# A change to a kernel

A Trainium2 kernel in raw Bass. Each change is traced through the code before it is run; then its result is given, and at the end why.

## The inputs

From the reference program:

~~~python
kernel_name = 'mk_seq_preln_d1_jaxref_r4_a3904e'
_drawn_inputs = setup_inputs
def setup_inputs(seed: int=0):
    np.random.seed(seed)
    _w = jnp.asarray
    def _L0_attn_setup():
        import jax, jax.numpy as jnp
        from jax import lax
        import numpy as np
        B, S, D = (4, 512, 256)
        D_INNER, D_STATE, D_CONV = (512, 16, 4)
        def silu(v):
            return v * jax.nn.sigmoid(v)
        key = jax.random.key(seed)
        ks = jax.random.split(key, 7)
        return {'x': jax.random.normal(ks[0], (B, S, D), jnp.float32), 'w_in': jax.random.normal(ks[1], (D, 2 * D_INNER), jnp.float32) * 0.02, 'conv_w': jax.random.normal(ks[2], (D_INNER, 1, D_CONV), jnp.float32) * 0.1, 'conv_b': jax.random.normal(ks[3], (D_INNER,), jnp.float32) * 0.01, 'w_B': jax.random.normal(ks[4], (D_INNER, D_STATE), jnp.float32) * 0.02, 'w_C': jax.random.normal(ks[5], (D_STATE, D_INNER), jnp.float32) * 0.02, 'w_out': jax.random.normal(ks[6], (D_INNER, D), jnp.float32) * 0.02}
    _L0_attn_in = _L0_attn_setup()
    def _L0_ffn_setup():
        import jax, jax.numpy as jnp
        import numpy as np
        TOP_K = 2
        key = jax.random.key(seed)
        ks = jax.random.split(key, 6)
        B, S, D, E = (8, 1024, 256, 8)
        s = 1.0 / np.sqrt(D)
        return {'x': jax.random.normal(ks[0], (B, S, D), dtype=jnp.float32), 'Wr': jax.random.normal(ks[1], (D, E), dtype=jnp.float32) * s, 'br': jnp.zeros((E,), dtype=jnp.float32), 'W1': jax.random.normal(ks[2], (E, D, D), dtype=jnp.float32) * s, 'b1': jnp.zeros((E, D), dtype=jnp.float32), 'W2': jax.random.normal(ks[3], (E, D, D), dtype=jnp.float32) * s, 'b2': jnp.zeros((E, D), dtype=jnp.float32)}
    _L0_ffn_in = _L0_ffn_setup()
    _d = {'L0_attn_x': _L0_attn_in['x'], 'L0_attn_w_in': _L0_attn_in['w_in'], 'L0_attn_conv_w': _L0_attn_in['conv_w'], 'L0_attn_conv_b': _L0_attn_in['conv_b'], 'L0_attn_w_B': _L0_attn_in['w_B'], 'L0_attn_w_C': _L0_attn_in['w_C'], 'L0_attn_w_out': _L0_attn_in['w_out'], 'L0_ffn_Wr': _L0_ffn_in['Wr'], 'L0_ffn_br': _L0_ffn_in['br'], 'L0_ffn_W1': _L0_ffn_in['W1'], 'L0_ffn_b1': _L0_ffn_in['b1'], 'L0_ffn_W2': _L0_ffn_in['W2'], 'L0_ffn_b2': _L0_ffn_in['b2']}
    _x0 = _d['L0_attn_x']
    _d['L0_attn_x'] = jax.random.normal(jax.random.fold_in(jax.random.key(seed), 1), (8, 1024, 256), dtype=_x0.dtype)
    del _x0
    return _d
def setup_inputs(seed=0):
    import zlib
    import numpy as np
    out = dict(_drawn_inputs(seed))
    spreads = {'L0_ffn_br': (0.0, 0.1), 'L0_ffn_b1': (0.0, 0.8), 'L0_ffn_b2': (0.0, 2.0)}
    factors = {'L0_attn_w_in': 8.0,
     'L0_attn_conv_w': 8.0,
     'L0_attn_conv_b': 8.0,
     'L0_attn_w_B': 8.0,
     'L0_attn_w_C': 8.0,
     'L0_attn_w_out': 8.0,
     'L0_ffn_Wr': 3.65,
     'L0_ffn_W1': 3.131,
     'L0_ffn_W2': 2.772}
    for name, (base, spread) in spreads.items():
        noise = np.random.default_rng([zlib.crc32(name.encode()), seed]).standard_normal(out[name].shape)
        drawn = base * np.exp(spread * noise) if base else spread * noise
        out[name] = jnp.asarray(drawn.astype(out[name].dtype))
    for name, factor in factors.items():
        out[name] = (out[name] * factor).astype(out[name].dtype)
    return out
~~~

## The kernel

This version passes the check below. Parts that the changes do not touch are left out, as marked.

~~~python
from contextlib import ExitStack
import concourse.bass as bass
from concourse import mybir
ALU = mybir.AluOpType
ACT = mybir.ActivationFunctionType
F32 = mybir.dt.float32
F32R = mybir.dt.float32r
U32 = mybir.dt.uint32
P = 128
DECAY, GAIN = 0.9, 0.1
EPS = 1e-5
TOP_K = 2
def build_block(nc, x, w_in, conv_w, conv_b, w_B, w_C, w_out, Wr, br, W1, b1, W2, b2, out):
    B, S, D = x.shape
    DI = w_out.shape[0]
    NST = w_B.shape[1]
    TAPS = conv_w.shape[2]
    E = Wr.shape[1]
    CH = 512
    PER = S // CH
    NC = B * PER
    TT = CH // P
    KD = D // P
    JD = DI // P
    JF = TOP_K * KD
    HALO = TAPS - 1
    REP = P // (2 * NST)
# ... lines 28 to 30 left out
    with ExitStack() as ctx:
        def sb(name, shape, dt=F32):
            return ctx.enter_context(nc.sbuf_tensor(name, shape, dt))
        def sem(name):
            return ctx.enter_context(nc.semaphore(name))
# ... lines 36 to 39 left out
        b_mix = sb("b_mix", [P, JD, P], F32R)
# ... lines 41 to 68 left out
        xn2_hi, xn2_lo = sb("xn2_hi", [P, KD, CH], F32R), sb("xn2_lo", [P, KD, CH], F32R)
        first_tok = sb("first_tok", [P, KD])
        conv = sb("conv", [P, JD, CH + HALO])
        xc_hi, xc_lo = sb("xc_hi", [P, JD, CH], F32R), sb("xc_lo", [P, JD, CH], F32R)
# ... lines 73 to 76 left out
        hid = sb("hid", [P, JF, CH])
        hid_hi, hid_lo = sb("hid_hi", [P, JF, CH], F32R), sb("hid_lo", [P, JF, CH], F32R)
        turn = [ctx.enter_context(nc.psum_tensor(f"turn{k}", [P, CH], F32)) for k in range(KD)]
        tok = [ctx.enter_context(nc.psum_tensor(f"tok{h}", [P, CH], F32)) for h in range(2)]
        blk = [ctx.enter_context(nc.psum_tensor(f"blk{j}", [P, CH], F32)) for j in range(JD)]
# ... lines 82 to 97 left out
        t1_hi, t1_lo = sem("t1_hi"), sem("t1_lo")
        t2_hi, t2_lo = sem("t2_hi"), sem("t2_lo")
# ... lines 100 to 103 left out
        silu_set = sem("silu_set")
        xc_hi_set, xc_lo_set = sem("xc_hi_set"), sem("xc_lo_set")
        z_ready = sem("z_ready")
        gate_set = sem("gate_set")
# ... lines 108 to 112 left out
        mixed = sem("mixed")
        mid_set = sem("mid_set")
        b2_added = sem("b2_added")
        first_set = sem("first_set")
        scored = sem("scored")
        route_step = sem("route_step")
        e_hi, e_lo = sem("e_hi"), sem("e_lo")
        b_sel = sem("b_sel")
        up_ready = sem("up_ready")
        gelu_set = sem("gelu_set")
        g_hi = sem("g_hi")
        g_lo0, g_lo1 = sem("g_lo0"), sem("g_lo1")
        down_ready = sem("down_ready")
        done = sem("done")
        stored = [sem("stored0"), sem("stored1")]
        passed = sem("passed")
        NW = 7 + P // NST
        raw_in, raw_out, raw_c = gate[:], hid[:, 0:JD * D // CH, :], conv[:, 0, 0:DI]
        block = ctx.enter_context(nc.Block())
        def steps(eng, prologue, step, epilogue):
            prologue()
            with eng.Fori(0, NC // 2 - 1) as i:
                step(i * 2, 0, i, True)
                step(i * 2 + 1, 1, i, True)
            step(NC - 2, 0, NC // 2 - 1, False)
            epilogue()
        @block.sync
        def _(sp):
            sp.dma_start(x_in[:], x_t[0]).then_inc(x_loaded, 16)
            sp.dma_start(raw_in.rearrange("p j c -> p (j c)").rearrange("p (k c) -> p k c", k=KD),
                         w_in.rearrange("(k p) c -> p k c", p=P)).then_inc(win_loaded, 16)
            sp.dma_start(tap_w[:], conv_w.rearrange("(j p) o t -> p j (o t)", p=P)).then_inc(w_loaded, 16)
            with nc.allow_non_contiguous_dma(reason="small transposed loads, once"):
                sp.dma_start(tap_b[:], conv_b.rearrange("(j p) -> p j", p=P)).then_inc(w_loaded, 16)
                sp.dma_start(b1_all[:], b1.rearrange("e (k p) -> p e k", p=P)).then_inc(w_loaded, 16)
            sp.dma_start(wb_raw[:], w_B.rearrange("(j p) s -> p j s", p=P)).then_inc(w_loaded, 16)
            for r in range(P // NST):
                sp.dma_start(raw_c[r * NST:(r + 1) * NST, :], w_C).then_inc(w_loaded, 16)
            sp.dma_start(raw_out.rearrange("p h c -> p (h c)").rearrange("p (j c) -> p j c", j=JD),
                         w_out.rearrange("(j p) c -> p j c", p=P)).then_inc(win_loaded, 16)
            sp.dma_start(x_mid[:, 0], x_t[0]).then_inc(res_loaded[0], 16)
            sp.wait_ge(norm1_ready, 1)
            sp.dma_start(x_in[:], x_t[1]).then_inc(x_loaded, 16)
            sp.dma_start(w_router[:], Wr.rearrange("(k p) e -> p k e", p=P)).then_inc(w_loaded, 16)
            sp.dma_start(b_router[:], br.rearrange("(o e) -> o e", o=1)).then_inc(w_loaded, 16)
            sp.dma_start(w1_all[:].rearrange("p e (k d) -> p e k d", k=KD),
                         W1.rearrange("e (k p) d -> p e k d", p=P)).then_inc(e_loaded, 16)
            sp.dma_start(w2_all[:].rearrange("p e (k d) -> p e k d", k=KD),
                         W2.rearrange("e (k p) d -> p e k d", p=P)).then_inc(e_loaded, 16)
            sp.dma_start(b2_all[:], b2.rearrange("(o e) d -> o e d", o=1).broadcast_to([P, E, D])).then_inc(w_loaded, 16)
            sp.dma_start(x_mid[:, 1], x_t[1]).then_inc(res_loaded[1], 16)
            def fetch(c):
                sp.wait_ge(norm1_ready, c)
                sp.dma_start(x_in[:], x_t[c]).then_inc(x_loaded, 16)
            def store(f, q):
                sp.wait_ge(done, f * 2 + 4)
                sp.dma_start(out_t[f], x_mid[:, q]).then_inc(stored[q], 16)
            def refill(c, q, seq):
                sp.wait_ge(stored[q], seq * 16)
                sp.dma_start(x_mid[:, q], x_t[c]).then_inc(res_loaded[q], 16)
            def step(f, q, seq, ahead):
                if ahead:
                    fetch(f + 3)
                store(f, q)
                refill(f + 2, q, seq + 1)
            fetch(2)
            with sp.Fori(0, NC // 2 - 2) as i:
                step(i * 2, 0, i, True)
                step(i * 2 + 1, 1, i, True)
            step(NC - 4, 0, NC // 2 - 2, True)
            step(NC - 3, 1, NC // 2 - 2, False)
            store(NC - 2, 0)
            store(NC - 1, 1)
            for q in range(2):
                sp.wait_ge(stored[q], 16 * (NC // 2))
        @block.gpsimd
        def _(pool):
            nc.gpsimd.memset(minus_half[:], -0.5).then_inc(consts_set, 1)
            nc.gpsimd.memset(ident[:], 0.0).then_inc(consts_set, 1)
            nc.gpsimd.memset(decay[:], DECAY).then_inc(consts_set, 1)
            pool.wait_ge(consts_set, 3)
            nc.gpsimd.affine_select(out=ident[:], in_=ident[:], compare_op=ALU.not_equal, fill=1.0, base=0,
                                    pattern=[[-1, P]], channel_multiplier=1).then_inc(consts_set, 1)
            pool.wait_ge(consts_set, 4)
            def pow1(c):
                pool.wait_ge(stats1_ready, c + 1)
                nc.gpsimd.tensor_tensor(rstd1[:], var_eps1[:], minus_half[:], ALU.pow).then_inc(rstd1_set, 1)
            def norm1(c):
                pool.wait_ge(rstd1_set, c + 1)
                pool.sem_inc(passed, 1)
                for n in range(TT):
                    ins = nc.gpsimd.tensor_scalar(normed[:, n, :], x_in[:, n, :], neg_mean[:, n:n + 1],
                                                  rstd1[:, n:n + 1], ALU.add, ALU.mult)
                ins.then_inc(norm1_ready, 1)
            def pow2(f, h):
                pool.wait_ge(stats2_ready, f * 2 + h + 1)
                n = slice(2 * h, 2 * h + 2)
                nc.gpsimd.tensor_tensor(rstd2[:, n], var_eps2[:, n], minus_half[:, n], ALU.pow).then_inc(rstd2_set, 1)
            def split_conv(a, js):
                for j in js:
                    pool.wait_ge(xc_hi_set, a * JD + j + 1)
                    nc.gpsimd.tensor_tensor(xc_lo[:, j, :], conv[:, j, 0:CH], xc_hi[:, j, :].bitcast(F32),
                                            ALU.subtract).then_inc(xc_lo_set, 1)
            def split_hidden(f):
                for j in range(0, JF, 2):
                    pool.wait_ge(g_hi, f * JF + j + 1)
                    nc.gpsimd.tensor_tensor(hid_lo[:, j, :], hid[:, j, :], hid_hi[:, j, :].bitcast(F32),
                                            ALU.subtract).then_inc(g_lo0, 1)
            def split_y(a):
                for j in range(JD):
                    pool.wait_ge(y_hi_set, a * JD + j + 1)
                    nc.gpsimd.tensor_tensor(y_lo[:, j, :], gate[:, j, :], y_hi[:, j, :].bitcast(F32),
                                            ALU.subtract).then_inc(y_lo_set, 1)
            def add_b2(f, q):
                pool.wait_ge(b_sel, (f - q) * 2 + 4)
                pool.wait_ge(norm2_ready, f * 2 + 2)
                for n in range(TT):
                    ins = nc.gpsimd.tensor_tensor(x_mid[:, q, n, :], x_mid[:, q, n, :], b2_sel[:], ALU.add)
                ins.then_inc(b2_added, 1)
            def prologue():
                pow1(0)
                norm1(0)
                pow1(1)
                pool.wait_ge(turned1, KD)
                norm1(1)
                split_conv(0, range(JD))
                split_y(0)
            def step(f, q, seq, more):
                a = f + 1
                pow2(f, 0)
                split_conv(a, (0, 1))
                pow2(f, 1)
                split_conv(a, (2, 3))
                if more:
                    pow1(a + 1)
                    pool.wait_ge(turned2, f * KD + KD)
                    norm1(a + 1)
                add_b2(f, q)
                split_hidden(f)
                split_y(a)
            def epilogue():
                f = NC - 1
                pow2(f, 0)
                pow2(f, 1)
                add_b2(f, 1)
                split_hidden(f)
            steps(pool, prologue, step, epilogue)
        @block.scalar
        def _(act):
            def hi(dst, src, scale=1.0):
                return nc.scalar.activation(dst, src, ACT.Copy, scale=scale)
            act.wait_ge(win_loaded, 32)
            hi(w_in_hi[:].rearrange("p k c -> p (k c)"), raw_in.rearrange("p j c -> p (j c)")).then_inc(w_hi_set, 1)
            hi(w_out_hi[:].rearrange("p k c -> p (k c)"), raw_out.rearrange("p h c -> p (h c)")).then_inc(w_hi_set, 1)
            act.wait_ge(w_loaded, 16 * NW)
            nc.scalar.activation(state[:, 0, :], raw_c, ACT.Copy, scale=GAIN).then_inc(w_hi_set, 1)
            act.wait_ge(w_hi_set, 3)
            hi(c_mix[:], state[:, 0, :]).then_inc(w_hi_set, 1)
            for r in range(REP):
                hi(b_mix[:, :, 2 * r * NST:(2 * r + 1) * NST], wb_raw[:]).then_inc(w_hi_set, 1)
            def turn1_hi(c):
                for k in range(KD):
                    act.wait_ge(turned1, c * KD + k + 1)
                    hi(xn1_hi[:, k, :], turn[k][:]).then_inc(t1_hi, 1)
            def turn2_hi(f):
                for k in range(KD):
                    act.wait_ge(turned2, f * KD + k + 1)
                    hi(xn2_hi[:, k, :], turn[k][:]).then_inc(t2_hi, 1)
            def first_token(seq):
                act.wait_ge(turned_first, seq + 1)
                for k in range(KD):
                    hi(first_tok[:, k:k + 1], turn[k][:, 0:1]).then_inc(first_set, 1)
            def first_taps(a):
                act.wait_ge(edge_set, a + 1)
                for j in range(JD):
                    act.wait_ge(xp_ready, a * JD + j + 1)
                    nc.scalar.activation(conv[:, j, HALO:HALO + CH], blk[j][:], ACT.Identity, bias=tap_b[:, j:j + 1],
                                         scale=tap_w[:, j, 0:1]).then_inc(tap_first, 1)
            def silu(a, j):
                act.wait_ge(tap_added, a * JD * HALO + (j // 2) * 2 * HALO + 2 * (HALO - 1) + j % 2 + 1)
                nc.scalar.activation(conv[:, j, 0:CH], conv[:, j, 0:CH], ACT.Silu).then_inc(silu_set, 1)
            def silu_hi(a, j):
                act.wait_ge(silu_set, a * JD + j + 1)
                hi(xc_hi[:, j, :], conv[:, j, 0:CH]).then_inc(xc_hi_set, 1)
            def gates(a, j):
                act.wait_ge(z_ready, a * JD + j + 1)
                nc.scalar.activation(gate[:, j, :], blk[j][:], ACT.Silu).then_inc(gate_set, 1)
            def warm(func):
                nc.scalar.activation(unused[:], minus_half[0:1, 0:1], func)
            def choose_w(e, t, which):
                raw, his, scale = ((w1_all, w1_hi, 1.0), (w2_all, w2_hi, 1.0 / TOP_K))[which]
                hi(his[:, t, :], raw[:, bass.ds(e, 1), :].rearrange("p o c -> p (o c)"), scale).then_inc(e_hi, 1)
            def gelus(f):
                for j in range(JF + 1):
                    if j < JF:
                        act.wait_ge(up_ready, f * JF + j + 1)
                        nc.scalar.activation(hid[:, j, :], blk[j][:], ACT.Gelu,
                                             bias=b1_sel[:, j // KD, j % KD:j % KD + 1]).then_inc(gelu_set, 1)
                    if j > 0:
                        act.wait_ge(gelu_set, f * JF + j)
                        hi(hid_hi[:, j - 1, :], hid[:, j - 1, :]).then_inc(g_hi, 1)
            def state_hi(a, qa):
                act.wait_ge(scanned, a + 1)
                hi(state_mix[:], state[:, qa, :]).then_inc(h_hi, 1)
            def y_his(a):
                for j in range(JD):
                    act.wait_ge(y_set, a * JD + j + 1)
                    hi(y_hi[:, j, :], gate[:, j, :]).then_inc(y_hi_set, 1)
# ... lines 321 to 333 left out
            def step(f, q, seq, more):
# ... lines 335 to 352 left out
                if q == 0:
                    act.wait_ge(e_loaded, 32)
                    act.wait_ge(route_step, seq * 3 + 3)
                    act.sem_inc(passed, 1)
                    chosen = []
                    for t in range(TOP_K):
                        chosen.append(nc.scalar.value_load(expert[0:1, t:t + 1], min_val=0, max_val=E - 1))
                        choose_w(chosen[t], t, 0)
                state_hi(a, qa)
                if q == 0:
                    for t in range(TOP_K):
                        choose_w(chosen[t], t, 1)
                    act.wait_ge(b_sel, seq * 4 + 1)
                gelus(f)
                if more:
                    turn1_hi(a + 1)
                y_his(a)
                warm(ACT.Silu)
            def epilogue():
                turn2_hi(NC - 1)
                gelus(NC - 1)
            steps(act, prologue, step, epilogue)
        @block.vector
        def _(dve):
            def lo(dst, src, hi):
                return nc.vector.tensor_tensor(dst, src, hi.bitcast(F32), ALU.subtract)
            dve.sem_inc(done, 2)
            def stats1(c):
                dve.wait_ge(x_loaded, c * 16 + 16)
                for n in range(TT):
                    ins = nc.vector.bn_stats(stats1_t[:, n, :], x_in[:, n, :])
                ins.then_inc(stat1_step, 1)
                if not (isinstance(c, int) and c == 0):
                    dve.wait_ge(norm1_ready, c)
                dve.wait_ge(stat1_step, c * 2 + 1)
                dve.sem_inc(passed, 1)
                for n in range(TT):
                    ins = nc.vector.bn_aggr(mean_var1[:, n, :], stats1_t[:, n, :])
                ins.then_inc(stat1_step, 1)
                dve.wait_ge(stat1_step, c * 2 + 2)
                nc.vector.tensor_scalar(neg_mean[:], mean_var1[:, :, 0], -1.0, None, ALU.mult)
                nc.vector.tensor_scalar(var_eps1[:], mean_var1[:, :, 1], EPS, None, ALU.add).then_inc(stats1_ready, 1)
            def residual(f, q, seq, h):
                if h == 0:
                    dve.wait_ge(res_loaded[q], seq * 16 + 16)
                dve.wait_ge(mixed, f * 2 + h + 1)
                rows = x_mid[:, q, 2 * h:2 * h + 2, :].rearrange("p n d -> p (n d)")
                nc.vector.tensor_tensor(rows, tok[h][:], rows, ALU.add).then_inc(mid_set, 1)
            def stats2(f, q, h, between=(None, None)):
                dve.wait_ge(mid_set, f * 2 + h + 1)
                tiles = (2 * h, 2 * h + 1)
                for n in tiles:
# ... lines 405 to 418 left out
            def norm2(f, q, h):
                dve.wait_ge(rstd2_set, f * 2 + h + 1)
                for n in (2 * h, 2 * h + 1):
                    ins = nc.vector.tensor_scalar(normed[:, n, :], x_mid[:, q, n, :], mean_var2[:, n, 0:1],
                                                  rstd2[:, n:n + 1], ALU.subtract, ALU.mult)
                ins.then_inc(norm2_ready, 1)
            def turn1_lo(c):
                for k in range(KD):
                    dve.wait_ge(t1_hi, c * KD + k + 1)
                    lo(xn1_lo[:, k, :], turn[k][:], xn1_hi[:, k, :]).then_inc(t1_lo, 1)
            def turn2_lo(f):
                for k in range(KD):
                    dve.wait_ge(t2_hi, f * KD + k + 1)
                    lo(xn2_lo[:, k, :], turn[k][:], xn2_hi[:, k, :]).then_inc(t2_lo, 1)
            def tap(a, j, t):
                if t == 1:
                    dve.wait_ge(tap_first, a * JD + j + 1)
                else:
                    dve.wait_ge(tap_added, a * JD * HALO + j // 2 * 2 * HALO + (t - 2) * 2 + j % 2 + 1)
                cols = conv[:, j, HALO - t:HALO - t + CH]
                nc.vector.scalar_tensor_tensor(cols, blk[j][:], tap_w[:, j, t:t + 1], cols, ALU.mult,
                                               ALU.add).then_inc(tap_added, 1)
            def taps(a, pair):
                for t in range(1, TAPS):
                    tap(a, 2 * pair, t)
                    tap(a, 2 * pair + 1, t)
            def hidden_lo(f):
                for j in range(1, JF, 2):
                    dve.wait_ge(g_hi, f * JF + j + 1)
                    lo(hid_lo[:, j, :], hid[:, j, :], hid_hi[:, j, :]).then_inc(g_lo1, 1)
            def edge(c, opens):
                if opens:
                    src = tap_b[:].rearrange("p (j o) -> p j o", o=1).broadcast_to([P, JD, HALO])
                else:
                    src = conv[:, :, CH:CH + HALO]
                if not (isinstance(c, int) and c == 0):
                    dve.wait_ge(xc_lo_set, c * JD)
                nc.vector.tensor_copy(conv[:, :, 0:HALO], src).then_inc(edge_set, 1)
            def scan(a, qa):
                dve.wait_ge(u_ready, a + 1)
                start = 0.0 if qa == 0 else state[:, 0, CH - 1:CH]
                nc.vector.tensor_tensor_scan(state[:, qa, :], decay[:], tok[1][:], start, ALU.mult,
                                             ALU.add).then_inc(scanned, 1)
            def state_lo(a, qa):
                dve.wait_ge(h_hi, a + 1)
                lo(state_mix[P // 2:P, :], state[P // 2:P, qa, :], state_mix[P // 2:P, :]).then_inc(h_lo, 1)
            def ys(a):
                for j in range(JD):
                    dve.wait_ge(c_ready, a * JD + j + 1)
                    nc.vector.tensor_tensor(gate[:, j, :], blk[j][:], gate[:, j, :], ALU.mult).then_inc(y_set, 1)
            def finish(f, q, h):
                dve.wait_ge(down_ready, f * 2 + h + 1)
                dve.wait_ge(b2_added, f + 1)
                rows = x_mid[:, q, 2 * h:2 * h + 2, :].rearrange("p n d -> p (n d)")
                nc.vector.tensor_tensor(rows, tok[h][:], rows, ALU.add).then_inc(done, 1)
            def route(seq):
                dve.wait_ge(scored, seq + 1)
                nc.vector.tensor_tensor(scores[:], tok[0][0:1, 0:E], b_router[:], ALU.add).then_inc(route_step, 1)
                dve.wait_ge(route_step, seq * 3 + 1)
                dve.sem_inc(passed, 1)
                nc.vector.max(best[:], scores[:]).then_inc(route_step, 1)
                dve.wait_ge(route_step, seq * 3 + 2)
                dve.sem_inc(passed, 1)
                nc.vector.max_index(expert[:], best[:], scores[:]).then_inc(route_step, 1)
            def read_choice(seq):
                dve.wait_ge(e_loaded, 32)
                dve.wait_ge(route_step, seq * 3 + 3)
                dve.sem_inc(passed, 1)
                return [nc.vector.value_load(expert[0:1, t:t + 1], min_val=0, max_val=E - 1) for t in range(TOP_K)]
            def choose_w(seq, chosen, which):
                raw, his, los, scale = ((w1_all, w1_hi, w1_lo, 1.0), (w2_all, w2_hi, w2_lo, 1.0 / TOP_K))[which]
                for t, e in enumerate(chosen):
                    dve.wait_ge(e_hi, seq * 4 + which * TOP_K + t + 1)
                    nc.vector.scalar_tensor_tensor(
                        los[:, t, :], raw[:, bass.ds(e, 1), :].rearrange("p o c -> p (o c)"), scale,
                        his[:, t, :].bitcast(F32), ALU.mult, ALU.subtract).then_inc(e_lo, 1)
            def choose_b(seq, chosen):
                for t, e in enumerate(chosen):
                    ins = nc.vector.tensor_copy(b1_sel[:, t, :], b1_all[:, bass.ds(e, 1), :].rearrange("p o k -> p (o k)"))
                ins.then_inc(b_sel, 1)
                nc.vector.tensor_scalar(b2_half[:], b2_all[:, bass.ds(chosen[0], 1), :].rearrange("p o d -> p (o d)"),
                                        1.0 / TOP_K, None, ALU.mult).then_inc(b_sel, 1)
                dve.wait_ge(b_sel, seq * 4 + 2)
                nc.vector.scalar_tensor_tensor(
                    b2_sel[:], b2_all[:, bass.ds(chosen[1], 1), :].rearrange("p o d -> p (o d)"),
                    1.0 / TOP_K, b2_half[:], ALU.mult, ALU.add).then_inc(b_sel, 2)
            def prologue():
                stats1(0)
                dve.wait_ge(w_hi_set, 1)
                lo(w_in_lo[:].rearrange("p k c -> p (k c)"), raw_in.rearrange("p j c -> p (j c)"),
                   w_in_hi[:].rearrange("p k c -> p (k c)")).then_inc(w_lo_set, 1)
                turn1_lo(0)
                dve.wait_ge(w_hi_set, 2)
                lo(w_out_lo[:].rearrange("p k c -> p (k c)"), raw_out.rearrange("p h c -> p (h c)"),
                   w_out_hi[:].rearrange("p k c -> p (k c)")).then_inc(w_lo_set, 1)
                dve.wait_ge(w_hi_set, 4 + REP)
                for r in range(REP):
                    lo(b_mix[:, :, (2 * r + 1) * NST:(2 * r + 2) * NST], wb_raw[:],
                       b_mix[:, :, 2 * r * NST:(2 * r + 1) * NST]).then_inc(w_lo_set, 1)
                for r in (P // 4, 3 * P // 4):
                    rows = slice(r, r + P // 4)
                    lo(c_mix[rows, :], state[rows, 0, :], c_mix[rows, :]).then_inc(w_lo_set, 1)
                edge(0, True)
                stats1(1)
# ... lines 523 to 528 left out
                turn1_lo(1)
                ys(0)
            def step(f, q, seq, more):
                a, qa = f + 1, 1 - q
# ... lines 533 to 536 left out
                tap(a, 2, 2)
                stats2(f, q, 0, (lambda: tap(a, 3, 2), lambda: tap(a, 2, 3)))
                tap(a, 3, 3)
                norm2(f, q, 0)
                residual(f, q, seq, 1)
                stats2(f, q, 1)
                if q == 0:
                    route(seq)
                norm2(f, q, 1)
                if q == 0:
                    chosen = read_choice(seq)
                if more:
                    stats1(a + 1)
                turn2_lo(f)
                if q == 0:
                    choose_w(seq, chosen, 0)
                    choose_b(seq, chosen)
                scan(a, qa)
                state_lo(a, qa)
                if q == 0:
                    choose_w(seq, chosen, 1)
                if more:
                    edge(a + 1, qa == 1)
                hidden_lo(f)
                if more:
                    turn1_lo(a + 1)
                ys(a)
                finish(f, q, 0)
                finish(f, q, 1)
            def epilogue():
                f = NC - 1
                for h in range(2):
                    residual(f, 1, NC // 2 - 1, h)
                    stats2(f, 1, h)
                norm2(f, 1, 0)
                norm2(f, 1, 1)
                turn2_lo(f)
                hidden_lo(f)
                finish(f, 1, 0)
                finish(f, 1, 1)
            steps(dve, prologue, step, epilogue)
        @block.tensor
        def _(pe):
            mm = nc.tensor.matmul
            def turns(tiles, sem_out):
                for k in range(KD):
                    for t in tiles:
                        ins = nc.tensor.transpose(turn[k][:, t * P:(t + 1) * P], normed[:, t, k * P:(k + 1) * P],
                                                  ident[:])
                    if sem_out is not None:
                        ins.then_inc(sem_out, 1)
                return ins
            def turns1(c):
                pe.wait_ge(norm1_ready, c + 1)
                turns(range(TT), turned1)
            def project(j, whi, wlo, his, los, los_ready, c, sem_out):
                dst = blk[j][:]
                for k in range(KD):
                    mm(dst, whi(k), his(k), start=(k == 0), stop=False)
                    mm(dst, wlo(k), his(k), start=False, stop=False)
                for k in range(KD):
                    if los_ready is not None:
                        pe.wait_ge(los_ready, c * KD + k + 1)
                    ins = mm(dst, whi(k), los(k), start=False, stop=(k == KD - 1))
                ins.then_inc(sem_out, 1)
            def in_proj(a, j, part, sem_out):
                cols = slice(part * DI + j * P, part * DI + (j + 1) * P)
                project(j, lambda k: w_in_hi[:, k, cols], lambda k: w_in_lo[:, k, cols],
                        lambda k: xn1_hi[:, k, :], lambda k: xn1_lo[:, k, :],
                        t1_lo if part == 0 and j == 0 else None, a, sem_out)
            def xp(a):
                pe.wait_ge(t1_hi, a * KD + KD)
                for j in range(JD):
                    if not (isinstance(a, int) and a == 0):
                        pe.wait_ge(y_set, a * JD - JD + j + 1)
                    in_proj(a, j, 0, xp_ready)
            def z(a, j):
                pe.wait_ge(tap_added, a * JD * HALO + (j // 2) * 2 * HALO + 2 * (HALO - 1) + j % 2 + 1)
                in_proj(a, j, 1, z_ready)
            def up(f, q, seq, to_turn):
                pe.wait_ge(t2_hi, f * KD + KD)
                for j in range(JF):
                    if q == 0 and j % KD == 0:
                        pe.wait_ge(e_lo, seq * 4 + j // KD + 1)
                    if not (isinstance(f, int) and f == NC - 1):
                        pe.wait_ge(gate_set, f * JD + JD + j + 1)
                    t, m = j // KD, j % KD
                    project(j, lambda k: w1_hi[:, t, k * D + m * P:k * D + (m + 1) * P],
                            lambda k: w1_lo[:, t, k * D + m * P:k * D + (m + 1) * P],
                            lambda k: xn2_hi[:, k, :], lambda k: xn2_lo[:, k, :], t2_lo if j == 0 else None, f, up_ready)
                    if j == 2 and to_turn is not None:
                        turns1(to_turn)
            def tokens(h, j, last, his, los, whi, wlo):
                for n in range(2):
                    rows = slice((2 * h + n) * P, (2 * h + n + 1) * P)
                    dst = tok[h][:, n * D:(n + 1) * D]
                    mm(dst, his[:, j, rows], whi, start=(j == 0 and n == 0), stop=False, skip_group_check=True)
                    mm(dst, his[:, j, rows], wlo, start=False, stop=False, skip_group_check=True)
                    ins = mm(dst, los[:, j, rows], whi, start=False, stop=(last and n == 1), skip_group_check=True)
                return ins
            def down(f, h):
                for j in range(JF):
                    if h == 0:
                        pe.wait_ge((g_lo0, g_lo1)[j % 2], f * (JF // 2) + j // 2 + 1)
                    t, cols = j // KD, slice(j % KD * D, (j % KD + 1) * D)
                    ins = tokens(h, j, j == JF - 1, hid_hi, hid_lo, w2_hi[:, t, cols], w2_lo[:, t, cols])
                ins.then_inc(down_ready, 1)
            def out_proj(f, h):
                pe.wait_ge(done, f * 2 + h + 1)
                for j in range(JD):
                    if h == 0:
                        pe.wait_ge(y_lo_set, f * JD + j + 1)
                    ins = tokens(h, j, j == JD - 1, y_hi, y_lo, w_out_hi[:, j, :], w_out_lo[:, j, :])
                ins.then_inc(mixed, 1)
            def state_in(a):
                for part, ready in ((xc_hi, xc_hi_set), (xc_lo, xc_lo_set)):
                    for j in range(JD):
                        pe.wait_ge(ready, a * JD + j + 1)
                        ins = mm(tok[1][:], b_mix[:, j, :], part[:, j, :], start=(part is xc_hi and j == 0),
                                 stop=(part is xc_lo and j == JD - 1))
                ins.then_inc(u_ready, 1)
            def state_out(a):
                pe.wait_ge(h_lo, a + 1)
                for j in range(JD):
                    if not (isinstance(a, int) and a == 0):
                        pe.wait_ge(gelu_set, (a - 1) * JF + j + 1)
                    mm(blk[j][:], c_mix[:, j * P:(j + 1) * P], state_mix[:], start=True,
                       stop=True).then_inc(c_ready, 1)
            def prologue():
                pe.wait_ge(consts_set, 4)
                turns1(0)
                pe.wait_ge(w_lo_set, 1)
                xp(0)
                for j in range(JD):
                    z(0, j)
                pe.wait_ge(w_lo_set, 4 + REP)
                state_in(0)
                turns1(1)
                pe.wait_ge(gate_set, JD)
                state_out(0)
            def step(f, q, seq, more):
                a = f + 1
                xp(a)
                out_proj(f, 0)
                out_proj(f, 1)
                z(a, 0)
                z(a, 1)
                pe.wait_ge(norm2_ready, f * 2 + 1)
                ins = turns(range(2), None)
                if q == 0:
                    ins.then_inc(turned_first, 1)
                z(a, 2)
                if q == 0:
                    pe.wait_ge(first_set, seq * KD + KD)
                    for k in range(KD):
                        ins = mm(tok[0][0:1, 0:E], first_tok[:, k:k + 1], w_router[:, k, :], start=(k == 0),
                                 stop=(k == KD - 1))
                    ins.then_inc(scored, 1)
                z(a, 3)
                pe.wait_ge(norm2_ready, f * 2 + 2)
                turns(range(2, TT), turned2)
                state_in(a)
                up(f, q, seq, a + 1 if more else None)
                state_out(a)
                if q == 0:
                    pe.wait_ge(e_lo, seq * 4 + 4)
                down(f, 0)
                down(f, 1)
            def epilogue():
                f = NC - 1
                out_proj(f, 0)
                out_proj(f, 1)
                pe.wait_ge(norm2_ready, 2 * NC)
                turns(range(TT), turned2)
                pe.wait_ge(y_set, NC * JD)
                up(f, 1, None, None)
                down(f, 0)
                down(f, 1)
            steps(pe, prologue, step, epilogue)
_INS = ["L0_attn_x", "L0_attn_w_in", "L0_attn_conv_w", "L0_attn_conv_b", "L0_attn_w_B", "L0_attn_w_C",
        "L0_attn_w_out", "L0_ffn_Wr", "L0_ffn_br", "L0_ffn_W1", "L0_ffn_b1", "L0_ffn_W2", "L0_ffn_b2"]
def kernel(**inputs):
    import numpy as _np
    import concourse.bacc as _bacc
    from concourse import mybir as _mybir
    from concourse.bass_utils import run_bass_kernel_spmd as _run
    nc = _bacc.Bacc("TRN2", target_bir_lowering=False, num_devices=1)
    arrays, args = {}, []
    for name in _INS:
        a = _np.ascontiguousarray(inputs[name])
        arrays[f"in_{name}"] = a
        args.append(nc.dram_tensor(f"in_{name}", a.shape, _mybir.dt.from_np(a.dtype), kind="ExternalInput").ap())
    shape = inputs["L0_attn_x"].shape
    args.append(nc.dram_tensor("out_0", shape, F32, kind="ExternalOutput").ap())
# ... lines 731 to 734 left out
~~~

## The check

Each version is built for the chip and then run in the instruction-level simulator with its race detector on. The run must end, and the outputs must be finite and agree with the reference within bounds. A version can fail by a data race, a semaphore race, a deadlock, NaN or inf, wrong values, a read of memory that it has not written, or a refusal by the build. The simulator fills memory that was never written with NaN and refuses most reads of bytes that still belong to an earlier tile. The race detector takes semaphore waits and drains, with what follows from them, as order. Queue order serves between TensorE's matmuls and transposes, except in the row-tile case below; on another engine it does not order a compute instruction's write after an earlier compute instruction's read, whatever the distance. It also counts as data races, when nothing orders them, two engines on one PSUM bank and 32-partition quadrant, reads included; two matmuls from different row tiles of one tiling mode into one bank and quadrant; and two Pool instructions in which different Q7 cores both read or both write the same 16 partitions, the cores being counted from each operand's start partition. A wait on an engine's compute instruction covers its earlier compute instructions. Most reads of SBUF or PSUM bytes last written under another tensor's name are refused, padding included.

## Change 1, to the kernel above

~~~diff
--- before.py
+++ after.py
@@ -121,7 +121,7 @@
         up_ready = sem("up_ready")
         gelu_set = sem("gelu_set")
         g_hi = sem("g_hi")
-        g_lo0, g_lo1 = sem("g_lo0"), sem("g_lo1")
+        g_lo = sem("g_lo")
         down_ready = sem("down_ready")
         done = sem("done")
         stored = [sem("stored0"), sem("stored1")]
@@ -213,11 +213,6 @@
                     pool.wait_ge(xc_hi_set, a * JD + j + 1)
                     nc.gpsimd.tensor_tensor(xc_lo[:, j, :], conv[:, j, 0:CH], xc_hi[:, j, :].bitcast(F32),
                                             ALU.subtract).then_inc(xc_lo_set, 1)
-            def split_hidden(f):
-                for j in range(0, JF, 2):
-                    pool.wait_ge(g_hi, f * JF + j + 1)
-                    nc.gpsimd.tensor_tensor(hid_lo[:, j, :], hid[:, j, :], hid_hi[:, j, :].bitcast(F32),
-                                            ALU.subtract).then_inc(g_lo0, 1)
             def split_y(a):
                 for j in range(JD):
                     pool.wait_ge(y_hi_set, a * JD + j + 1)
@@ -243,19 +238,17 @@
                 split_conv(a, (0, 1))
                 pow2(f, 1)
                 split_conv(a, (2, 3))
+                add_b2(f, q)
                 if more:
                     pow1(a + 1)
                     pool.wait_ge(turned2, f * KD + KD)
                     norm1(a + 1)
-                add_b2(f, q)
-                split_hidden(f)
                 split_y(a)
             def epilogue():
                 f = NC - 1
                 pow2(f, 0)
                 pow2(f, 1)
                 add_b2(f, 1)
-                split_hidden(f)
             steps(pool, prologue, step, epilogue)
         @block.scalar
         def _(act):
@@ -364,9 +357,9 @@
                         choose_w(chosen[t], t, 1)
                     act.wait_ge(b_sel, seq * 4 + 1)
                 gelus(f)
+                y_his(a)
                 if more:
                     turn1_hi(a + 1)
-                y_his(a)
                 warm(ACT.Silu)
             def epilogue():
                 turn2_hi(NC - 1)
@@ -443,9 +436,9 @@
                     tap(a, 2 * pair, t)
                     tap(a, 2 * pair + 1, t)
             def hidden_lo(f):
-                for j in range(1, JF, 2):
+                for j in range(JF):
                     dve.wait_ge(g_hi, f * JF + j + 1)
-                    lo(hid_lo[:, j, :], hid[:, j, :], hid_hi[:, j, :]).then_inc(g_lo1, 1)
+                    lo(hid_lo[:, j, :], hid[:, j, :], hid_hi[:, j, :]).then_inc(g_lo, 1)
             def edge(c, opens):
                 if opens:
                     src = tap_b[:].rearrange("p (j o) -> p j o", o=1).broadcast_to([P, JD, HALO])
@@ -485,17 +478,17 @@
                 dve.wait_ge(route_step, seq * 3 + 3)
                 dve.sem_inc(passed, 1)
                 return [nc.vector.value_load(expert[0:1, t:t + 1], min_val=0, max_val=E - 1) for t in range(TOP_K)]
-            def choose_w(seq, chosen, which):
+            def choose_w(seq, chosen, t, which):
                 raw, his, los, scale = ((w1_all, w1_hi, w1_lo, 1.0), (w2_all, w2_hi, w2_lo, 1.0 / TOP_K))[which]
-                for t, e in enumerate(chosen):
-                    dve.wait_ge(e_hi, seq * 4 + which * TOP_K + t + 1)
-                    nc.vector.scalar_tensor_tensor(
-                        los[:, t, :], raw[:, bass.ds(e, 1), :].rearrange("p o c -> p (o c)"), scale,
-                        his[:, t, :].bitcast(F32), ALU.mult, ALU.subtract).then_inc(e_lo, 1)
-            def choose_b(seq, chosen):
+                dve.wait_ge(e_hi, seq * 4 + which * TOP_K + t + 1)
+                nc.vector.scalar_tensor_tensor(
+                    los[:, t, :], raw[:, bass.ds(chosen[t], 1), :].rearrange("p o c -> p (o c)"), scale,
+                    his[:, t, :].bitcast(F32), ALU.mult, ALU.subtract).then_inc(e_lo, 1)
+            def choose_b1(seq, chosen):
                 for t, e in enumerate(chosen):
                     ins = nc.vector.tensor_copy(b1_sel[:, t, :], b1_all[:, bass.ds(e, 1), :].rearrange("p o k -> p (o k)"))
                 ins.then_inc(b_sel, 1)
+            def choose_b2(seq, chosen):
                 nc.vector.tensor_scalar(b2_half[:], b2_all[:, bass.ds(chosen[0], 1), :].rearrange("p o d -> p (o d)"),
                                         1.0 / TOP_K, None, ALU.mult).then_inc(b_sel, 1)
                 dve.wait_ge(b_sel, seq * 4 + 2)
@@ -545,23 +538,27 @@
                 norm2(f, q, 1)
                 if q == 0:
                     chosen = read_choice(seq)
-                if more:
-                    stats1(a + 1)
+                if q == 0:
+                    choose_w(seq, chosen, 0, 0)
                 turn2_lo(f)
                 if q == 0:
-                    choose_w(seq, chosen, 0)
-                    choose_b(seq, chosen)
+                    choose_w(seq, chosen, 1, 0)
+                    choose_b1(seq, chosen)
                 scan(a, qa)
+                if q == 0:
+                    choose_b2(seq, chosen)
                 state_lo(a, qa)
-                if q == 0:
-                    choose_w(seq, chosen, 1)
                 if more:
                     edge(a + 1, qa == 1)
+                    stats1(a + 1)
+                if q == 0:
+                    for t in range(TOP_K):
+                        choose_w(seq, chosen, t, 1)
                 hidden_lo(f)
+                ys(a)
+                finish(f, q, 0)
                 if more:
                     turn1_lo(a + 1)
-                ys(a)
-                finish(f, q, 0)
                 finish(f, q, 1)
             def epilogue():
                 f = NC - 1
@@ -589,23 +586,24 @@
             def turns1(c):
                 pe.wait_ge(norm1_ready, c + 1)
                 turns(range(TT), turned1)
-            def project(j, whi, wlo, his, los, los_ready, c, sem_out):
+            def project(j, whi, wlo, his, los, ready, c, sem_out):
                 dst = blk[j][:]
                 for k in range(KD):
+                    if ready is not None:
+                        pe.wait_ge(ready[0], c * KD + k + 1)
                     mm(dst, whi(k), his(k), start=(k == 0), stop=False)
                     mm(dst, wlo(k), his(k), start=False, stop=False)
                 for k in range(KD):
-                    if los_ready is not None:
-                        pe.wait_ge(los_ready, c * KD + k + 1)
+                    if ready is not None:
+                        pe.wait_ge(ready[1], c * KD + k + 1)
                     ins = mm(dst, whi(k), los(k), start=False, stop=(k == KD - 1))
                 ins.then_inc(sem_out, 1)
             def in_proj(a, j, part, sem_out):
                 cols = slice(part * DI + j * P, part * DI + (j + 1) * P)
                 project(j, lambda k: w_in_hi[:, k, cols], lambda k: w_in_lo[:, k, cols],
                         lambda k: xn1_hi[:, k, :], lambda k: xn1_lo[:, k, :],
-                        t1_lo if part == 0 and j == 0 else None, a, sem_out)
+                        (t1_hi, t1_lo) if part == 0 and j == 0 else None, a, sem_out)
             def xp(a):
-                pe.wait_ge(t1_hi, a * KD + KD)
                 for j in range(JD):
                     if not (isinstance(a, int) and a == 0):
                         pe.wait_ge(y_set, a * JD - JD + j + 1)
@@ -613,8 +611,7 @@
             def z(a, j):
                 pe.wait_ge(tap_added, a * JD * HALO + (j // 2) * 2 * HALO + 2 * (HALO - 1) + j % 2 + 1)
                 in_proj(a, j, 1, z_ready)
-            def up(f, q, seq, to_turn):
-                pe.wait_ge(t2_hi, f * KD + KD)
+            def up(f, q, seq):
                 for j in range(JF):
                     if q == 0 and j % KD == 0:
                         pe.wait_ge(e_lo, seq * 4 + j // KD + 1)
@@ -623,9 +620,8 @@
                     t, m = j // KD, j % KD
                     project(j, lambda k: w1_hi[:, t, k * D + m * P:k * D + (m + 1) * P],
                             lambda k: w1_lo[:, t, k * D + m * P:k * D + (m + 1) * P],
-                            lambda k: xn2_hi[:, k, :], lambda k: xn2_lo[:, k, :], t2_lo if j == 0 else None, f, up_ready)
-                    if j == 2 and to_turn is not None:
-                        turns1(to_turn)
+                            lambda k: xn2_hi[:, k, :], lambda k: xn2_lo[:, k, :],
+                            (t2_hi, t2_lo) if j == 0 else None, f, up_ready)
             def tokens(h, j, last, his, los, whi, wlo):
                 for n in range(2):
                     rows = slice((2 * h + n) * P, (2 * h + n + 1) * P)
@@ -637,7 +633,7 @@
             def down(f, h):
                 for j in range(JF):
                     if h == 0:
-                        pe.wait_ge((g_lo0, g_lo1)[j % 2], f * (JF // 2) + j // 2 + 1)
+                        pe.wait_ge(g_lo, f * JF + j + 1)
                     t, cols = j // KD, slice(j % KD * D, (j % KD + 1) * D)
                     ins = tokens(h, j, j == JF - 1, hid_hi, hid_lo, w2_hi[:, t, cols], w2_lo[:, t, cols])
                 ins.then_inc(down_ready, 1)
@@ -648,12 +644,14 @@
                         pe.wait_ge(y_lo_set, f * JD + j + 1)
                     ins = tokens(h, j, j == JD - 1, y_hi, y_lo, w_out_hi[:, j, :], w_out_lo[:, j, :])
                 ins.then_inc(mixed, 1)
-            def state_in(a):
-                for part, ready in ((xc_hi, xc_hi_set), (xc_lo, xc_lo_set)):
-                    for j in range(JD):
-                        pe.wait_ge(ready, a * JD + j + 1)
-                        ins = mm(tok[1][:], b_mix[:, j, :], part[:, j, :], start=(part is xc_hi and j == 0),
-                                 stop=(part is xc_lo and j == JD - 1))
+            def state_in_hi(a):
+                for j in range(JD):
+                    pe.wait_ge(xc_hi_set, a * JD + j + 1)
+                    mm(tok[1][:], b_mix[:, j, :], xc_hi[:, j, :], start=(j == 0), stop=False)
+            def state_in_lo(a):
+                for j in range(JD):
+                    pe.wait_ge(xc_lo_set, a * JD + j + 1)
+                    ins = mm(tok[1][:], b_mix[:, j, :], xc_lo[:, j, :], start=False, stop=(j == JD - 1))
                 ins.then_inc(u_ready, 1)
             def state_out(a):
                 pe.wait_ge(h_lo, a + 1)
@@ -670,7 +668,8 @@
                 for j in range(JD):
                     z(0, j)
                 pe.wait_ge(w_lo_set, 4 + REP)
-                state_in(0)
+                state_in_hi(0)
+                state_in_lo(0)
                 turns1(1)
                 pe.wait_ge(gate_set, JD)
                 state_out(0)
@@ -681,26 +680,30 @@
                 out_proj(f, 1)
                 z(a, 0)
                 z(a, 1)
+                if q == 1:
+                    z(a, 2)
                 pe.wait_ge(norm2_ready, f * 2 + 1)
                 ins = turns(range(2), None)
                 if q == 0:
                     ins.then_inc(turned_first, 1)
-                z(a, 2)
-                if q == 0:
+                    z(a, 2)
                     pe.wait_ge(first_set, seq * KD + KD)
                     for k in range(KD):
                         ins = mm(tok[0][0:1, 0:E], first_tok[:, k:k + 1], w_router[:, k, :], start=(k == 0),
                                  stop=(k == KD - 1))
                     ins.then_inc(scored, 1)
                 z(a, 3)
+                state_in_hi(a)
                 pe.wait_ge(norm2_ready, f * 2 + 2)
                 turns(range(2, TT), turned2)
-                state_in(a)
-                up(f, q, seq, a + 1 if more else None)
+                state_in_lo(a)
+                up(f, q, seq)
                 state_out(a)
                 if q == 0:
                     pe.wait_ge(e_lo, seq * 4 + 4)
                 down(f, 0)
+                if more:
+                    turns1(a + 1)
                 down(f, 1)
             def epilogue():
                 f = NC - 1
@@ -709,7 +712,7 @@
                 pe.wait_ge(norm2_ready, 2 * NC)
                 turns(range(TT), turned2)
                 pe.wait_ge(y_set, NC * JD)
-                up(f, 1, None, None)
+                up(f, 1, None)
                 down(f, 0)
                 down(f, 1)
             steps(pe, prologue, step, epilogue)
~~~

### Trace

1. The diff, hunk by hunk.
 - `g_lo0, g_lo1` become `g_lo`.
 - Pool: `split_hidden` is removed (hid, hid_hi, hid_lo). `add_b2` moves ahead of `pow1`/`norm1` (x_mid, b2_sel, normed, rstd1).
 - Scalar: `y_his(a)` moves ahead of `turn1_hi(a + 1)` (y_hi, xn1_hi, turn banks).
 - Vector: `hidden_lo` covers all j. `choose_w` takes one t and `choose_b` is split in two. `stats1(a + 1)` moves after `edge`, and `turn1_lo(a + 1)` after `ys` and `finish(f, q, 0)`.
 - Tensor: `project` waits on hi and lo per k, while the blanket waits in `xp` and `up` go. `turns1` leaves `up` for the gap between the two `down` calls. `down` waits on `g_lo`.
 - Tensor: `state_in` is split into `state_in_hi` and `state_in_lo` (tok[1], xc_hi_set, xc_lo_set, u_ready). `z(a, 2)` moves earlier when q is 1, and `state_in_hi(a)` moves ahead of `pe.wait_ge(norm2_ready, f * 2 + 2)`.

2. `g_lo` counts. JF is 2*2 = 4. `hidden_lo(f)` increments four times, and `down(f, 0)` waits for `f * JF + j + 1`: 1..4 at f=0, 29..32 at f=7, 61..64 at f=15. Each hid_lo slice is written by Vector before its read. For the overwrite, hid_lo(f) follows `finish(f-1, q, 1)`, which waited on down_ready 2f, set after the last read of hid_lo by `down(f-1, 1)`. This closes.

3. Do the removed waits in `xp` and `up` expose xn1 or xn2? Project j=0 waits t1_hi at a*2+1 and a*2+2 before reading the matching k, then t1_lo likewise. Every later j is behind those waits on the same queue. At a=1 the values are 3 and 4. `up` does the same with t2_hi and t2_lo. The turn banks rewritten by `turns1(a + 1)` have also been read by then, because j=0 of `up` waited for both t2_lo increments. Closed by `pe.wait_ge(ready[1], c * KD + k + 1)`.

4. Vector's `choose_w(seq, chosen, 0, 0)` now precedes `turn2_lo(f)`. Is w1_lo still being read by the previous `up`? Vector waited e_hi seq*4+1, and Scalar issued that after its `gelus(f-1)` had waited up_ready through (f-1)*4+4. Those reads are over. b1_sel is rewritten after the same chain, so the gelu reads of it are covered too.
 b_sel per pair is 1, 2, then 4. Scalar waits 4s+1 and Pool 4s+4. Pool's earlier `add_b2` needs `choose_b2`, which needs only `scan`, hence u_ready, hence xc_lo from Pool's already issued `split_conv`. There is no cycle. b2_half and b2_sel are overwritten after `finish` waited b2_added, which Pool gave after b_sel reached its count and after its b2_sel reads.

5. Could moving `turns1` deadlock? `stats1(a+1)` comes before `hidden_lo`, so Pool can set norm1_ready. PE runs `down(f, 0)`, then `turns1`; Vector waits down_ready 2f+1 and only then t1_hi. Scalar's `y_his(a)` needs y_set from `ys(a)`, which Vector issues before its `finish(f, q, 0)`. Then `turn1_hi` runs, `turn1_lo` follows, and the final `finish` waits for `down(f, 1)`, which depends on none of these. It drains.
 normed is safe as well: Vector's next `norm2` comes after `turn1_lo(a+1)`, whose t1_hi wait follows turned1. `norm1(a+1)` keeps its turned2 wait.

6. tok[1] is the remaining place. Who uses it within a step? PE `out_proj(f, 1)` writes it and increments mixed to 2f+2. Vector's `residual(f, q, seq, 1)` waits for that and reads it: `nc.vector.tensor_tensor(rows, tok[h][:], rows, ALU.add).then_inc(mid_set, 1)`. Then PE opens a new group in the whole bank: `mm(tok[1][:], b_mix[:, j, :], xc_hi[:, j, :], start=(j == 0), stop=False)`.
 Before the change, `pe.wait_ge(norm2_ready, f * 2 + 2)` stood before that group. Vector raises norm2_ready to 2f+2 in `norm2(f, q, 1)`, behind the residual, so the read was covered.

7. What orders the read before the write now? Take f=0, q=0, a=1, and the waits PE passes after `out_proj(0, 1)`:
 - `z(1, 0)` to `z(1, 3)`: tap_added, at most 1*12 + 6 + 4 + 1 + 1 = 24. The 24th increment is `tap(a, 3, 3)`.
 - norm2_ready 1, from `norm2(0, 0, 0)`.
 - first_set 2, from Scalar, fed by turned_first.
 - xc_hi_set 5..8, from Scalar, fed by silu_set and so by tap_added.
 Vector's printed order is `tap(a, 3, 3)`, `norm2(f, q, 0)`, `residual(f, q, seq, 1)`. Every one of those Vector increments precedes the residual in program order, so none covers it.

8. Could a left-out line supply the order? Scalar's step is partly unseen, as are the start of Vector's step and part of `stats2`. The visible Scalar helpers behind xc_hi_set wait only on tap_added and silu_set. If Scalar waited turned2 before finishing `silu_hi(a, 3)`, it would be ordered after the residual, but PE would then wait for xc_hi_set ahead of its own turned2 increment and the kernel would hang. Nothing printed shows that order, so it is not assumed.

9. The middle trip f=7, q=1, a=8 has the same gap: tap_added up to 108, norm2_ready 15 and xc_hi_set up to 36 are passed, while the residual lies behind norm2_ready 15 and is covered only by 16. The step at f=14 repeats it. The first step already exposes the pair. Reader and writer share one PSUM bank and all four quadrants, which the Trainium skill's PSUM page says must be kept apart by semaphore per bank and quadrant; a PE write against a Vector read there is a collision.

10. The other tok uses hold. The router scores go to tok[0] after norm2_ready 2f+1, behind `residual(f, q, seq, 0)`. `down(f, 0)` follows e_lo, or on odd steps the earlier norm2_ready 2f+2. `down(f, 1)` on tok[1] follows h_lo, which comes after the scan's read.

11. Weighing: the counts, the new g_lo, the moved weights and the moved turns close. The unordered pair on tok[1] is present at every step from f=0 and does not rest on timing for a detector that follows waits. A hang would need a Scalar order that is not printed. The forecast is a data race between `residual(f, q, seq, 1)` and `state_in_hi(a)`.

Verdict before the run: it fails with a data race (chance of passing: 5 in 100).

### Result

The version failed with a data race.

~~~text
PsumBankConflict: PSUM bank conflict (core 0): PE WRITE(tok1) and the earlier DVE READ(tok1) both use PSUM bank 3, partitions 0-31, and nothing orders them: the earlier instruction is DVE instruction #73 and engine PE is only synchronized with DVE instructions through #72.
Prior Instruction I-1017 : DVE TensorTensor wait:S[mixed]>=R[DVE_tmp_1014] out=[dt.float32@x_mid_set+512:[[2048, 128], [1, 512]]] in=[dt.float32@tok1_set:[[512, 128], [1, 512]], dt.float32@x_mid_set+512:[[2048, 128], [1, 512]]] op=AluOpType.add  update:S[mid_set]++1
Current Instruction I-1842 :  PE Matmult wait:S[xc_hi_set]>=R[PE_tmp_1839] out=[dt.float32@tok1_set:[[512, 128], [1, 512]]] in=[dt.float32r@xc_hi_set:[[2048, 128], [1, 512]], dt.float32r@b_mix_set:[[512, 128], [1, 128]]] start_tensor_calc=True stop_tensor_calc=False tile_size=(128, 128) tile_position=(0, 0) 
~~~

## Trying a fix

Steps 6 and 7 found it. DVE instruction #73, I-1017, is `residual(f, q, seq, 1)` reading `tok1`; I-1842 is the first matmul of `state_in_hi(a)`, synchronized only through #72. PE must wait for the residual's own `mid_set` increment, count `f * 2 + 2`, before that matmul.

~~~diff
--- before.py
+++ after.py
@@ -694,4 +694,5 @@
                     ins.then_inc(scored, 1)
                 z(a, 3)
+                pe.wait_ge(mid_set, f * 2 + 2)
                 state_in_hi(a)
                 pe.wait_ge(norm2_ready, f * 2 + 2)
~~~

Each step adds two to `mid_set`, so `f * 2 + 2` covers the second residual: 2 at f=0, 16 at f=7. That residual needs `mixed` and `rstd2_set` for half 0, neither of which needs `state_in_hi(a)`, so the wait closes no printed cycle. Later increments follow `mixed` counts that PE gives after the wait. The remaining risk is a left-out Scalar order that puts `turn2_hi(f)` before the last `silu_hi`; it is likely absent. Chance of passing: 85 in 100.

The patched version passed the check.

The pass confirms that the wait on `mid_set` orders the residual's read before the write of tok[1], and that the left-out Scalar lines, at which the forecast guessed, bring no hang; the patched version was not run on a chip. The wait cures the fault with the count of the read itself. It gives up only an overlap of `state_in_hi(a)` with that residual; the hi half still stands ahead of the `norm2_ready` wait.

## Why change 1 failed

The rule that decides the case is the check's, and the Trainium skill's PSUM page gives it too: two engines on one PSUM bank and quadrant must be kept apart by a semaphore. Before the change, `pe.wait_ge(norm2_ready, f * 2 + 2)` stood before the whole of `state_in(a)` and covered the residual. Moving the hi half ahead of it took that order away.

On a chip (not run) an overlap would raise a collision error and spoil the read; a later write within the gap would replace out_proj's result before it is read.

The trace in hindsight. The forecast of the failure was right, and by the real cause: steps 6 and 7 decided it.

Step 4 is false where it says `choose_b2` "needs only `scan`": on Vector's queue it also stands behind `choose_w`, which waits e_hi, and `turn2_lo`, which waits t2_hi and so turned2. `add_b2` itself also waits norm2_ready 2f+2. No cycle follows from these.

Recounted, tap_added 24 and 108, xc_hi_set 36 and g_lo 61..64 hold.

Step 8 touched left-out Scalar lines; the message settles that they supply no order. The patched version's pass settles for the checker the moved `turns1`, `g_lo` and weight selection. No second fault showed.

To carry over. When a matmul group that opens a reused PSUM bank is moved ahead of a wait, check whether that wait also covered another engine's last access to the bank, read or write, and find an increment on a compute instruction of that engine, at or after that access, which the remaining waits reach; where there is none, wait on the access's own increment.
